# A change to a kernel

A Trainium2 kernel in raw Bass. Each change is traced through the code before it is run; then its result is given, and at the end why.

## The kernel

This version passes the check below. Parts that the changes do not touch are left out, as marked.

~~~python
from contextlib import ExitStack
import concourse.bass as bass
# ... lines 3 to 8 stand in the diff
P = 128
D = 64
K = 3
A = 3
TN = 125
LN_EPS = 1e-5
SIGMA_EPS = 1e-14
def gnn_kernel(nc, x, src, dst, attr, g, mu, sigma, root_w, bias, w_self1, w_neigh1, b1,
               w_self2, w_neigh2, b2, out):
    N = x.shape[0]
    E = src.shape[0]
    NT = N // TN
    NB = E // P
    CH = 125
    BC = NB // CH
    SB = 5
    NS = BC // SB
# ... lines 26 to 33 stand in the diff
            return ctx.enter_context(nc.sbuf_tensor(name, shape, dt))
        def ps(name, shape):
# ... lines 36 to 57 stand in the diff
        pidx = sb("pidx", [P, 1])
        ident = sb("ident", [P, P])
        later = sb("later", [P, P])
        tile_base = sb("tile_base", [P, NT])
        span = sb("span", [P, 2])
        spi = sb("spi", [P, 2], I32)
        sq_t = sb("sq_t", [P, 2])
# ... lines 65 to 72 stand in the diff
        w2 = sb("w2", [P, D])
        rcount = sb("rcount", [P, NT])
# ... lines 75 to 80 stand in the diff
        s_src = sem("s_src")
        s_attr = sem("s_attr")
        s_const = sem("s_const")
# ... lines 84 to 90 stand in the diff
        s_wt = sem("s_wt")
        s_wp = sem("s_wp")
# ... lines 93 to 126 stand in the diff
            last = 2 * D if n == 0 else 0
            def group(c, s, i):
                if n:
                    own = 0 if n == 1 else 2 * D
                    act.wait_ge(passes[n]["done"], 1)
                    act.wait_ge(e["tr"], c + 1)
                    act.copy(cat[0:TN, s, :, 0:D],
                             acc[0:TN, bass.ds(c * GT, GT), own:own + D]).then_inc(e["cata"], 1)
                act.wait_ge(e["tr"], c + 3)
# ... lines 136 to 142 left out
            if n == 0:
                act.wait_ge(e["finv"], 1)
                act.activation(f[:, :, 2 * D:3 * D], f[:, :, 0:D], ACT.Silu).then_inc(e["fina"], 1)
            if n != 1:
                act.wait_ge(e["finv"], 2)
                act.activation(f[:, :, D:2 * D], f[:, :, 0:D], ACT.Square).then_inc(e["fina"], 1)
                act.wait_ge(e["finv"], 3)
                act.activation(stat[0:TN, 2, :], stat[0:TN, 1, :], ACT.Sqrt, bias=eps_t[0:TN, :],
                               scale=1.0 / D).then_inc(e["fina"], 1)
        def epilogue_dve(dve, n, link):
            e, m = epis[n], passes[n]
# ... lines 154 to 160 stand in the diff
                dve.wait_ge(e["tr"], c + 1)
                if n == 0:
                    nc.vector.tensor_tensor(cat[0:TN, s, :, 0:K * D], acc[0:TN, bass.ds(c * GT, GT), 0:K * D],
                                            rc[:, :, None].broadcast_to([TN, GT, K * D]), ALU.mult).then_inc(e["catv"], 1)
                    dve.wait_ge(e["tr"], c + 3)
                    nc.vector.tensor_copy(catT[:, s, 1], ptr[s][1][:, 0:GT * TN].rearrange("p (t q) -> p t q", t=GT)).then_inc(e["evv"], 1)
                else:
                    nc.vector.tensor_tensor(cat[0:TN, s, :, D:2 * D], acc[0:TN, bass.ds(c * GT, GT), D:2 * D],
                                            rc[:, :, None].broadcast_to([TN, GT, D]), ALU.mult).then_inc(e["catv"], 1)
# ... lines 170 to 179 left out
                nc.vector.tensor_scalar(c, c, 0.0, None, ALU.max).then_inc(e["fin"], 1)
# ... lines 181 to 184 left out
                nc.vector.tensor_tensor(a, a, b, ALU.add).then_inc(e["finv"], 1)
                dve.wait_ge(e["fina"], 1)
                link(nc.vector.tensor_tensor(a, b, c, ALU.add))
            else:
                link(nc.vector.tensor_tensor(a, a, b, ALU.add))
                dve.sem_inc(e["finv"], 1)
            link(nc.vector.tensor_reduce(stat[0:TN, 0, :], a, AX_X, ALU.add))
            link(nc.vector.tensor_scalar(stat[0:TN, 0, :], stat[0:TN, 0, :], 1.0 / D, None, ALU.mult))
            nc.vector.tensor_tensor(a, a, stat[0:TN, 0, :, None].broadcast_to([TN, NT, D]), ALU.subtract).then_inc(e["finv"], 1)
            dve.wait_ge(e["fina"], 2 if n == 0 else 1)
            dve.wait_ge(e["finv"], 2)
            nc.vector.tensor_reduce(stat[0:TN, 1, :], b, AX_X, ALU.add).then_inc(e["finv"], 1)
# ... lines 197 to 202 stand in the diff
            sp.dma_start(dst_nat.bitcast(I32), nat(dst)).then_inc(s_load, 16)
            sp.dma_start(attr_nat.rearrange("p e a -> p (e a)"),
                         attr.rearrange("(q e) a -> q (e a)", q=CH)).then_inc(s_attr, 16)
            sp.dma_start(src_nat.bitcast(I32), nat(src)).then_inc(s_src, 16)
            for h in range(2):
                sp.dma_start(w0[h * D:(h + 1) * D, 0, :], g[:, h * D:(h + 1) * D]).then_inc(s_wt, 16)
            sp.dma_start(w0[0:D, 1, :], g[:, 2 * D:3 * D]).then_inc(s_wt, 16)
            sp.dma_start(w0[D:P, 1, :], root_w).then_inc(s_wt, 16)
# ... lines 211 to 216 stand in the diff
                sp.wait_ge(e["tr"], c + 1)
                sp.wait_ge(e["keep"], c + 1)
                sp.dma_start(cat[0:TN, s, :, 3 * D:4 * D],
                             xg[:, bass.ds(c * GT, GT), :]).then_inc(e[f"x{s}"], 16)
# ... lines 221 to 228 stand in the diff
        @block.gpsimd
        def _(pool):
            nc.gpsimd.iota(iota[:], pattern=[[1, P]], base=0, channel_multiplier=0,
                           allow_small_or_imprecise_dtypes=True).then_inc(s_const, 1)
            nc.gpsimd.iota(pidx[:], pattern=[[1, 1]], base=0, channel_multiplier=1,
# ... lines 234 to 254 stand in the diff
            act.dma_start(musig[:, 1, :], sigma.rearrange("k a -> (k a)").partition_broadcast(P)).then_inc(s_pre, 16)
            for j, b in enumerate((bias, b1, b2)):
                act.dma_start(bias_t[:, j, :], b.partition_broadcast(P)).then_inc(s_wt, 16)
            act.wait_ge(s_attr, 16)
            act.wait_ge(s_v, 1)
            for j in range(K * A):
                if j:
                    act.wait_ge(s_sq, 2 * j)
                act.activation(sq_nat, attr_nat[:, :, j % A], ACT.Square,
# ... lines 264 to 318 stand in the diff
                def group(c, s, i):
                    if n:
                        pe.wait_ge(e["cata"], c + 1)
                    else:
                        pe.wait_ge(e[f"x{s}"], 16 * (i + 1))
                    pe.wait_ge(e["catv"], c + 1)
                    for h in range(len(weights)):
                        for t in range(GT):
                            mm = pe.transpose(ptr[s][h][:, t * TN:(t + 1) * TN],
# ... lines 328 to 333 left out
                    for t in range(GT):
                        for h in range(len(weights)):
                            mm = pe.matmul(pout[s][0:TN, t * D:(t + 1) * D], catT[:, s, h, t, :], weights[h],
# ... lines 337 to 340 left out
        def _(dve):
            chain = [0]
            def link(ins):
                chain[0] += 1
                ins.then_inc(s_v, 1)
                dve.wait_ge(s_v, chain[0])
# ... lines 347 to 351 left out
            dve.wait_ge(s_const, 3)
            nc.vector.tensor_scalar(consts[:, 2, :], consts[:, 1, :], SIGMA_EPS, -2.0, ALU.add, ALU.mult)
            nc.vector.memset(eps_t[:], LN_EPS)
            link(nc.vector.tensor_scalar(ident[:], iota[:], pidx[:, 0:1], None, ALU.is_equal))
            nc.vector.reciprocal(consts[:, 3, :], consts[:, 2, :])
            link(nc.vector.tensor_scalar(later[:], iota[:], pidx[:, 0:1], None, ALU.is_gt))
            dve.wait_ge(s_load, 16)
# ... lines 359 to 364 stand in the diff
                if a == 0:
                    nc.vector.tensor_scalar(w_nat[:, k, :], sq_nat, consts[0:CH, 3, j:j + 1], None,
                                            ALU.mult).then_inc(s_sq, 1)
# ... lines 368 to 373 stand in the diff
            link(nc.vector.tensor_scalar(sq_t[0:CH], span[0:CH], 1.0 / TN, None, ALU.mult))
            link(nc.vector.tensor_copy(spi[0:CH], sq_t[0:CH]))
            link(nc.vector.tensor_copy(sq_t[0:CH], spi[0:CH]))
            for _ in range(1):
                link(nc.vector.scalar_tensor_tensor(fix[0:CH], sq_t[0:CH], float(TN), span[0:CH], ALU.mult, ALU.is_gt))
# ... lines 379 to 382 left out
            link(nc.vector.tensor_copy(win[0:CH, 0:1], sq_t[0:CH, 0:1]))
            link(nc.vector.tensor_tensor(win[0:CH, 1:2], sq_t[0:CH, 1:2], sq_t[0:CH, 0:1], ALU.subtract))
            nc.vector.tensor_scalar(win[0:CH, 1:2], win[0:CH, 1:2], 1.0, None, ALU.add).then_inc(s_wp, 1)
            for n, (f, k, m) in enumerate(evs):
# ... lines 387 to 424 stand in the diff
                        for t in range(NS):
                            nc.vector.tensor_tensor(
                                onehot[:, t, :, 0:TN],
# ... lines 428 to 445 stand in the diff
def kernel(**inputs):
    import numpy as np
    import concourse.bacc as bacc
    from concourse.bass_utils import run_bass_kernel_spmd
    nc = bacc.Bacc("TRN2", target_bir_lowering=False, num_devices=1)
    arrays, args = {}, []
    for name in _INS:
        a = np.ascontiguousarray(inputs[name])
        arrays[f"in_{name}"] = a
        args.append(nc.dram_tensor(f"in_{name}", a.shape, mybir.dt.from_np(a.dtype), kind="ExternalInput").ap())
    shape = arrays["in_x"].shape
    args.append(nc.dram_tensor("out", shape, F32, kind="ExternalOutput").ap())
# ... lines 458 to 460 left out
~~~

## The check

Each version is built for the chip and then run in the instruction-level simulator with its race detector on. The run must end, and the outputs must be finite and agree with the reference within bounds. A version can fail by a data race, a semaphore race, a deadlock, NaN or inf, wrong values, a read of memory that it has not written, or a refusal by the build. The simulator fills memory that was never written with NaN and refuses most reads of bytes that still belong to an earlier tile. The race detector takes semaphore waits and drains, with what follows from them, as order. Queue order serves between TensorE's matmuls and transposes, except in the row-tile case below; on another engine it does not order a compute instruction's write after an earlier compute instruction's read, whatever the distance. It also counts as data races, when nothing orders them, two engines on one PSUM bank and 32-partition quadrant, reads included; two matmuls from different row tiles of one tiling mode into one bank and quadrant; and two Pool instructions in which different Q7 cores both read or both write the same 16 partitions, the cores being counted from each operand's start partition. A wait on an engine's compute instruction covers its earlier compute instructions. Most reads of SBUF or PSUM bytes last written under another tensor's name are refused, padding included.

## Change 1, to the kernel above

~~~diff
--- before.py
+++ after.py
@@ -3,6 +3,9 @@
 from concourse import mybir
 F32 = mybir.dt.float32
 I32 = mybir.dt.int32
+I16 = mybir.dt.int16
+F16 = mybir.dt.float16
+BF16 = mybir.dt.bfloat16
 ALU = mybir.AluOpType
 ACT = mybir.ActivationFunctionType
 AX_X = mybir.AxisListType.X
@@ -26,8 +29,29 @@
     GT = 4
     NG = NT // GT
     assert NT * TN == N and NB * P == E and CH * BC == NB and NS * SB == BC and NG * GT == NT
+    PC = 50
+    PB = PC * BC
+    PAD = 3
+    GN = 5
+    TG = TN // GN
+    PAIRS = CH // 2
+    GP = 21
+    NGT = TN * GP
+    SQ = N // TN
+    CW = SQ * GN
+    KEY = 512
+    EXACT = 2048
+    SAFE = EXACT // (2 * P)
+    HALF = SQ // 2
+    MOST = 60
+    STORED = MOST + -(-2 * PAIRS // TG)
+    LP = (CH - PC) // 2
+    assert CW <= KEY and NGT >= PAIRS * (TG * NT // PAIRS + 2) and (LP + 1) * 2 > CH - PC
     AW = K * D + 1
     table1 = nc.dram_tensor("table_x1", [N, D], F32).ap()
+    w_dram = nc.dram_tensor("edge_weights", [P, K, NB], F32).ap()
+    group_dram = nc.dram_tensor("group_table", [2, NGT], I32).ap()
+    counts = nc.dram_tensor("counts", [STORED, TN, SQ, P], F16).ap()
     table2 = nc.dram_tensor("table_h", [N, D], F32).ap()
     with ExitStack() as ctx:
         def sb(name, shape, dt=F32):
@@ -36,22 +60,50 @@
             return ctx.enter_context(nc.psum_tensor(name, shape, F32))
         def sem(name):
             return ctx.enter_context(nc.semaphore(name))
-        src_col = sb("src_col", [P, NB], I32)
-        dst_col = sb("dst_col", [P, NB])
-        w_col = sb("w_col", [P, K, NB])
+        src_col = sb("src_col", [P, NB], I16)
+        dst_col = sb("dst_col", [P, NB], I16)
+        w_now = sb("w_now", [P, 2, K, BC])
+        key_col = sb("key_col", [P, PB + PAD])
+        sp_col = sb("sp_col", [P, PB + PAD])
         acc = sb("acc", [P, NT, AW])
         gath = sb("gath", [P, 2, BC, D])
-        wgath = sb("wgath", [P, BC, AW])
+        wide = sb("wide", [P, SQ * K * D // 2])
+        wgath = wide[:, 0:BC * AW].rearrange("p (b a) -> p b a", b=BC)
+        w_col = wide[:, 0:K * NB].rearrange("p (k b) -> p k b", k=K)
+        split = wide[:].bitcast(BF16).rearrange("p (s k d) -> p s k d", s=SQ, k=K)
+        tile_a = sb("tile_a", [P, SQ, P], F16)
+        cell_oh = sb("cell_oh", [P, 2, KEY], F16)
+        sp_oh = sb("sp_oh", [P, 2, P], F16)
+        iota_h = sb("iota_h", [P, KEY], F16)
+        zero_h = sb("zero_h", [P, P], F16)
+        key_base = sb("key_base", [P, 1])
+        group_first = sb("group_first", [P, GP + 1])
+        below = sb("below", [P, GP + 1])
+        gtab = sb("gtab", [P, 3, GP])
+        gtab_i = sb("gtab_i", [P, 2, GP], I32)
+        cell_max = sb("cell_max", [P, 2])
+        bad_col = sb("bad_col", [P, 1])
+        row = sb("row", [1, 3, P])
+        num = sb("num", [1, 8])
+        num_i = sb("num_i", [1, 8], I32)
+        dense_sum = sb("dense_sum", [P, D])
         onehot = sb("onehot", [P, NS, SB, P])
         idx = sb("idx", [P, 2, BC], I32)
         local = sb("local", [P, BC])
         acc_flat = acc[:].rearrange("p t a -> p (t a)")
         attr_nat = acc_flat[0:CH, 0:A * BC * P].rearrange("p (e a) -> p e a", a=A)
         w_nat = acc_flat[0:CH, A * BC * P:2 * A * BC * P].rearrange("p (k e) -> p k e", k=K)
-        dst_nat = wgath[:].rearrange("p b a -> p (b a)")[0:CH, 0:BC * P]
-        src_nat = gath[:].rearrange("p s b d -> p (s b d)")[0:CH, 0:BC * P]
+        ab = tile_a[:].rearrange("p s d -> p (s d)").bitcast(F32)
+        dst_nat = ab[0:CH, 0:BC * P]
+        src_nat = ab[0:CH, BC * P:2 * BC * P]
         sq_nat = onehot[:].rearrange("p n b c -> p (n b c)")[0:CH, 0:BC * P]
-        assert 2 * A * BC * P <= NT * AW and BC * P <= BC * AW
+        t_nat = [wide[0:CH, j * BC * P:(j + 1) * BC * P] for j in range(3)]
+        gflat = gath[:].rearrange("p s b d -> p (s b d)")
+        first_dst = gflat[0:TN, 0:PB]
+        unused = gflat[0:TN, BC * P // 2:BC * P // 2 + PB]
+        group_tab = acc[TN:TN + 1].rearrange("o t a -> o (t a)")[:, 0:2 * NGT].bitcast(I32) \
+            .rearrange("o (j g) -> o j g", j=2)
+        assert 2 * A * BC * P <= NT * AW and PB <= BC * P // 2
         musig = sb("musig", [P, 2, K * A])
         consts = sb("consts", [P, 4, K * A])
         iota = sb("iota", [P, P])
@@ -65,8 +117,9 @@
         fix = sb("fix", [P, 2])
         win = sb("win", [P, 2])
         win_tab = sb("win_tab", [1, 3, P], I32)
-        cat = sb("cat", [P, 2, GT, 2 * P])
-        catT = sb("catT", [P, 2, 2, GT, TN])
+        cat = wide[:, 0:2 * GT * 2 * P].rearrange("p (s t c) -> p s t c", s=2, t=GT)
+        catT = onehot[:].rearrange("p n b c -> p (n b c)")[:, 0:4 * GT * TN] \
+            .rearrange("p (s h t q) -> p s h t q", s=2, h=2, t=GT)
         bias_t = sb("bias_t", [P, 3, D])
         w0 = sb("w0", [P, 2, D])
         w1 = sb("w1", [P, D])
@@ -75,6 +128,7 @@
         stat = sb("stat", [P, 4, NT])
         eps_t = sb("eps_t", [P, 1])
         sums = ps("sums", [P, 512])
+        cells = ps("cells", [P, 512])
         ptr = [[ps(f"ptr{s}{h}", [P, 512]) for h in range(2)] for s in range(2)]
         pout = [ps(f"pout{s}", [P, 512]) for s in range(2)]
         s_load = sem("s_load")
@@ -84,7 +138,21 @@
         s_pre = sem("s_pre")
         s_sq = sem("s_sq")
         s_wexp = sem("s_wexp")
-        s_nat = [sem(f"s_nat{f}") for f in range(5)]
+        s_nat = [sem(f"s_nat{f}") for f in range(7)]
+        s_wdram = sem("s_wdram")
+        s_first = sem("s_first")
+        s_gdram = sem("s_gdram")
+        s_gtab = sem("s_gtab")
+        s_base = sem("s_base")
+        s_cready = sem("s_cready")
+        s_cused = sem("s_cused")
+        s_cells = sem("s_cells")
+        s_evac = sem("s_evac")
+        s_aout = sem("s_aout")
+        s_cmax = sem("s_cmax")
+        s_start = sem("s_start")
+        s_flag = sem("s_flag")
+        s_high = sem("s_high")
         s_tr = sem("s_tr")
         s_evv = sem("s_evv")
         s_eva = sem("s_eva")
@@ -93,34 +161,46 @@
         s_tab = sem("s_tab")
         s_v = sem("s_v")
         s_table = sem("s_table")
-        passes = []
-        for p in range(3):
-            passes.append({k: sem(f"s{p}_{k}") for k in (
-                "idx", "gath0", "gath1", "gfree", "wg", "local", "oh", "ohused", "added", "done")})
-        epis = []
-        for p in range(3):
-            epis.append({k: sem(f"e{p}_{k}") for k in (
-                "x0", "x1", "cata", "catv", "tr", "eva", "evv", "mm", "z", "keep", "fin", "finv", "fina", "seq")})
+        common = ("idx", "gath0", "gath1", "gfree", "local", "oh", "ohused", "added")
+        sage = ("done", "a0", "a1", "afree0", "afree1", "dense", "split", "splitv")
+        passes = [{k: sem(f"s{p}_{k}") for k in common + more} for p, more in enumerate((
+            ("wg", "w0", "w1", "done"), sage, sage, (), ()))]
+        common = ("catv", "tr", "eva", "mm", "z", "fin")
+        epis = [{k: sem(f"e{p}_{k}") for k in common + more} for p, more in enumerate((
+            ("x0", "x1", "evv", "keep", "finv", "fina"), ("cata",), ("cata", "finv", "fina")))]
         s_out = sem("s_out")
         s_tick = sem("s_tick")
         block = ctx.enter_context(nc.Block())
-        FIELDS = 5
+        FIELDS = 7
         EV = [(k, min(4, BC - k)) for k in range(0, BC, 4)]
         evs = [(f, k, m) for f in range(FIELDS) for k, m in EV]
-        nats = [src_nat, dst_nat] + [w_nat[:, k, :] for k in range(K)]
-        cols = [src_col[:], dst_col[:]] + [w_col[:, k, :] for k in range(K)]
+        nats = [src_nat, dst_nat, t_nat[2][0:PC], t_nat[0][0:PC]] + [w_nat[:, k, :] for k in range(K)]
+        cols = [src_col[:], dst_col[:], key_col[:, 0:PB], sp_col[:, 0:PB]] + [w_col[:, k, :] for k in range(K)]
+        firsts = [pout[0], pout[1], cells]
         banks = [ptr[0][0], ptr[0][1], ptr[1][0], ptr[1][1]]
-        def pairs(eng, n, body):
+        def pairs(eng, n, body, after=None):
             with eng.Fori(0, n // 2, 1) as i:
                 body(i * 2, 0, i)
                 body(i * 2 + 1, 1, i)
+                if after:
+                    after()
             if n % 2:
                 body(n - 1, 0, n // 2)
+        def counter(eng, name):
+            r = eng.alloc_register(name)
+            eng.reg_mov(r, 0)
+            return r
+        def within(v, lo, hi, why):
+            return nc.s_assert_within(v, lo, hi, skip_runtime_bounds_check_because=why)
+        def number(eng, j, lo, hi):
+            return eng.value_load(num_i[0:1, j:j + 1], min_val=lo, max_val=hi)
+        T_N, Q2, Q3, BAD = range(4)
         tables = [x, table1, table2]
         def evacuate(eng, n, f, k, m, done):
             eng.wait_ge(s_tr, n + 1)
             o = cols[f].rearrange("p (q k) -> p k q", k=BC)[:, k:k + m, :]
-            i = banks[n % 4][:, 0:m * CH].rearrange("p (k q) -> p k q", k=m)
+            nq = nats[f].shape[0]
+            i = banks[n % 4][:, 0:m * nq].rearrange("p (k q) -> p k q", k=m)
             (eng.copy if eng is nc.scalar else eng.tensor_copy)(o, i).then_inc(done, 1)
         def epilogue_act(act, n):
             e = epis[n]
@@ -154,7 +234,7 @@
             if n == 0:
                 link(nc.vector.tensor_scalar(rcount[0:TN, :], acc[0:TN, :, K * D], 1.0, None, ALU.max))
                 link(nc.vector.reciprocal(rcount[0:TN, :], rcount[0:TN, :]))
-            for free in ("tr", "z", "keep"):
+            for free in ("tr", "z", "keep")[:3 if n == 0 else 2]:
                 dve.sem_inc(e[free], 2)
             def group(c, s, i):
                 rc = rcount[0:TN, bass.ds(c * GT, GT)]
@@ -197,6 +277,36 @@
             dve.wait_ge(e["fina"], 3 if n == 0 else 2)
             link(nc.vector.reciprocal(stat[0:TN, 3, :], stat[0:TN, 2, :]))
             nc.vector.tensor_tensor(a, a, stat[0:TN, 3, :, None].broadcast_to([TN, NT, D]), ALU.mult).then_inc(e["fin"], 1)
+        def load_counts(sp, m):
+            sp.wait_ge(s_flag, 2)
+            with sp.If(number(sp, BAD, 0, 1) < 1):
+                sp.wait_ge(m["split"], 1)
+                n = number(sp, T_N, 1, MOST)
+                with sp.Fori(0, n, 1) as t:
+                    for h in range(2):
+                        sp.wait_ge(m[f"afree{h}"], t + 1)
+                        sp.dma_start(tile_a[0:TN, h * HALF:(h + 1) * HALF, :],
+                                     counts[bass.ds(t, 1), :, h * HALF:(h + 1) * HALF, :]
+                                     .rearrange("o p s d -> (o p) s d")).then_inc(m[f"a{h}"], 16)
+        def split_act(act, n):
+            m = passes[n + 1]
+            feat = (acc[0:TN, :, 0:D], acc[0:TN, :, 2 * D:3 * D])[n]
+            rest = acc[0:TN, :, D:2 * D]
+            act.wait_ge(epis[n]["fin"], 1)
+            act.sem_inc(m["split"], 1)
+            for k in range(K):
+                if k:
+                    act.wait_ge(m["splitv"], k)
+                act.copy(split[0:TN, :, k, :], feat if k == 0 else rest).then_inc(m["split"], 1)
+        def split_dve(n, link):
+            m, e = passes[n], nc.vector
+            feat = (acc[0:TN, :, 0:D], acc[0:TN, :, 2 * D:3 * D])[n - 1]
+            rest = acc[0:TN, :, D:2 * D]
+            for k in range(K - 1):
+                e.wait_ge(m["split"], k + 2)
+                e.tensor_tensor(rest, feat if k == 0 else rest, split[0:TN, :, k, :], ALU.subtract).then_inc(m["splitv"], 1)
+                e.wait_ge(m["splitv"], k + 1)
+            e.wait_ge(m["split"], K + 1)
         @block.sync
         def _(sp):
             nat = lambda a: a.rearrange("(q e) -> q e", q=CH)
@@ -211,6 +321,19 @@
             for t, a, b in ((w1, w_self1, w_neigh1), (w2, w_self2, w_neigh2)):
                 sp.dma_start(t[0:D, :], a).then_inc(s_wt, 16)
                 sp.dma_start(t[D:P, :], b).then_inc(s_wt, 16)
+            sp.wait_ge(s_evv, (len(evs) + 1) // 2)
+            sp.wait_ge(s_eva, len(evs) // 2)
+            sp.dma_start(w_dram, w_col).then_inc(s_wdram, 16)
+            sp.wait_ge(s_gtab, 1)
+            for j in range(2):
+                sp.dma_start(group_dram[j].rearrange("(q g) -> q g", q=TN), gtab_i[0:TN, j, :]).then_inc(s_gdram, 16)
+            sp.wait_ge(s_gdram, 32)
+            sp.dma_start(group_tab, group_dram.rearrange("(o j) g -> o j g", o=1)).then_inc(s_gdram, 16)
+            sp.wait_ge(s_wdram, 16)
+            def load_w(c, s, i):
+                sp.wait_ge(passes[0]["gfree"], c + 1)
+                sp.dma_start(w_now[:, s], w_dram[:, :, bass.ds(c * BC, BC)]).then_inc(passes[0][f"w{s}"], 16)
+            pairs(sp, CH, load_w)
             xg = x.rearrange("(t p) d -> p t d", p=TN)
             e = epis[0]
             def load_x(c, s, i):
@@ -221,8 +344,10 @@
             pairs(sp, NG, load_x)
             sp.wait_ge(epis[0]["fin"], 1)
             sp.dma_start(table1.rearrange("(t p) d -> p t d", p=TN), acc[0:TN, :, 0:D]).then_inc(s_table, 16)
+            load_counts(sp, passes[1])
             sp.wait_ge(epis[1]["fin"], 1)
             sp.dma_start(table2.rearrange("(t p) d -> p t d", p=TN), acc[0:TN, :, 2 * D:3 * D]).then_inc(s_table, 16)
+            load_counts(sp, passes[2])
             sp.wait_ge(epis[2]["fin"], 1)
             sp.dma_start(out.rearrange("(t p) d -> p t d", p=TN), acc[0:TN, :, 0:D]).then_inc(s_out, 16)
             sp.wait_ge(s_out, 16)
@@ -234,21 +359,29 @@
                            allow_small_or_imprecise_dtypes=True).then_inc(s_const, 1)
             nc.gpsimd.iota(tile_base[:], pattern=[[TN, NT]], base=0, channel_multiplier=0,
                            allow_small_or_imprecise_dtypes=True).then_inc(s_const, 1)
-            pool.wait_ge(s_const, 3)
-            for n, m in enumerate(passes):
-                if n:
-                    pool.wait_ge(s_table, 16 * n)
+            nc.gpsimd.iota(group_first[0:TN, :], pattern=[[GN, GP + 1]], base=0, channel_multiplier=GN * GP,
+                           allow_small_or_imprecise_dtypes=True).then_inc(s_const, 1)
+            nc.gpsimd.iota(iota_h[:], pattern=[[1, KEY]], base=0, channel_multiplier=0,
+                           allow_small_or_imprecise_dtypes=True).then_inc(s_const, 1)
+            def gather_chunks(m, n, first, many):
                 def gather(c, s, i):
+                    pool.wait_ge(m["gfree"], c + 1)
+                    pool.sem_inc(s_tick, 1)
+                    nc.gpsimd.tensor_copy(idx[:, s, :], src_col[:, bass.ds((c + first) * BC, BC)]).then_inc(m["idx"], 1)
                     pool.wait_ge(m["idx"], c + 1)
-                    pool.sem_inc(s_tick, 1)
-                    pool.wait_ge(m["gfree"], c + 1)
                     pool.sem_inc(s_tick, 1)
                     for b in range(BC):
                         pool.indirect_dma_start(
                             out=gath[:, s, b, :], out_offset=None, in_=tables[n],
                             in_offset=bass.IndirectOffsetOnAxis(ap=idx[:, s, b:b + 1], axis=0),
                         ).then_inc(m[f"gath{s}"], 16)
-                pairs(pool, CH, gather)
+                pairs(pool, many, gather)
+            gather_chunks(passes[0], 0, 0, CH)
+            for n in (1, 2):
+                pool.wait_ge(s_table, 16 * n)
+                with pool.If(number(pool, BAD, 0, 1) > 0):
+                    gather_chunks(passes[2 + n], n, 0, PC)
+                gather_chunks(passes[n], n, PC, CH - PC)
         @block.scalar
         def _(act):
             act.dma_start(musig[:, 0, :], mu.rearrange("k a -> (k a)").partition_broadcast(P)).then_inc(s_pre, 16)
@@ -264,55 +397,140 @@
                                bias=consts[0:CH, 0, j:j + 1]).then_inc(s_sq, 1)
             act.wait_ge(s_sq, 2 * K * A)
             for k in range(K):
-                act.activation(w_nat[:, k, :], w_nat[:, k, :], ACT.Exp).then_inc(s_nat[2 + k], 1)
+                act.activation(w_nat[:, k, :], w_nat[:, k, :], ACT.Exp).then_inc(s_nat[4 + k], 1)
             for n, (f, k, m) in enumerate(evs):
                 if n % 2:
                     evacuate(act, n, f, k, m, s_eva)
             act.wait_ge(s_evv, (len(evs) + 1) // 2)
             act.wait_ge(s_eva, len(evs) // 2)
-            for n, m in enumerate(passes):
-                def copy_idx(c, s, i):
-                    act.wait_ge(m["gfree"], c + 1)
-                    act.copy(idx[:, s, :], src_col[:, bass.ds(c * BC, BC)]).then_inc(m["idx"], 1)
-                pairs(act, CH, copy_idx)
+            act.wait_ge(s_start, 1)
+            column, tile_no, group_no = (counter(act, x) for x in ("column", "tile_no", "group_no"))
+            def store_groups():
+                q2 = number(act, Q2, 1, NGT // PAIRS)
+                with act.Fori(0, q2, 1):
+                    g = within(act.snap(group_no), 0, NGT, "as many groups as PAIRS * q2")
+                    j = within(act.snap(column), 0, TN - GN, "cleared at the end of a tile")
+                    act.wait_ge(s_cells, g + 1)
+                    act.copy(tile_a[0:TN, :, bass.ds(j, GN)],
+                             cells[0:TN, 0:CW].rearrange("p (s j) -> p s j", j=GN)).then_inc(s_evac, 1)
+                    act.reg_add(group_no, group_no, 1)
+                    act.reg_add(column, column, GN)
+                    with act.If(j >= TN - GN):
+                        t = within(act.snap(tile_no), 0, STORED - 1, "as many tiles as groups / TG")
+                        act.wait_ge(s_evac, g + 2)
+                        act.dma_start(counts[bass.ds(t, 1)].rearrange("o p s d -> (o p) s d"),
+                                      tile_a[0:TN]).then_inc(s_aout, 16)
+                        act.wait_ge(s_aout, t * 16 + 16)
+                        act.reg_mov(column, 0)
+                        act.reg_add(tile_no, tile_no, 1)
+            with act.Fori(0, PAIRS, 1):
+                store_groups()
+            for n in range(3):
                 epilogue_act(act, n)
+                if n < 2:
+                    split_act(act, n)
         @block.tensor
         def _(pe):
             pe.wait_ge(s_v, 4)
+            pe.wait_ge(s_nat[1], 1)
+            for k in range(BC):
+                t = pe.matmul(firsts[k // 10][0:TN, k % 10 * PC:(k % 10 + 1) * PC],
+                              dst_nat[0:PC, k * P:k * P + 1].broadcast_to([PC, TN]), ident[0:PC, 0:PC],
+                              start=True, stop=True)
+            t.then_inc(s_first, 1)
             for n, (f, k, m) in enumerate(evs):
                 if k == 0:
                     pe.wait_ge(s_nat[f], 1)
                 if n >= 4:
                     pe.wait_ge(s_eva if n % 2 else s_evv, (n - 4) // 2 + 1)
                 for j in range(m):
-                    t = pe.transpose(banks[n % 4][:, j * CH:(j + 1) * CH],
-                                     nats[f][:, (k + j) * P:(k + j + 1) * P], ident[0:CH, 0:CH])
+                    nq = nats[f].shape[0]
+                    t = pe.transpose(banks[n % 4][:, j * nq:(j + 1) * nq],
+                                     nats[f][:, (k + j) * P:(k + j + 1) * P], ident[0:nq, 0:nq])
                 t.then_inc(s_tr, 1)
             pe.wait_ge(s_wp, 1)
-            for j, (c, r) in enumerate(((0, ident), (1, ident), (1, later))):
-                t = pe.matmul(sums[0:1, j * P:j * P + CH], win[0:CH, c:c + 1], r[0:CH, 0:CH], start=True, stop=True)
+            for o, c, r in ((sums[0:1, 0:P], win[0:CH, 0:1], ident), (sums[0:1, P:2 * P], win[0:CH, 1:2], ident),
+                            (sums[0:1, 2 * P:3 * P], win[0:CH, 1:2], later), (sums[0:1, 3 * P:4 * P], sq_t[0:CH, 1:2], ident),
+                            (cells[0:1, 0:P], span[0:CH, 0:1], ident), (cells[0:1, P:2 * P], span[0:CH, 1:2], ident),
+                            (cells[0:1, 2 * P:3 * P], bad_col[0:CH, :], ident)):
+                t = pe.matmul(o[:, 0:CH], c, r[0:CH, 0:CH], start=True, stop=True)
             t.then_inc(s_wp, 1)
             pe.wait_ge(s_tab, 1)
-            for n, m in enumerate(passes):
+            windows, adds, pair_no, group_no, tile_no = (
+                counter(pe, x) for x in ("pe_windows", "pe_adds", "pe_pairs", "pe_groups", "pe_tiles"))
+            def sum_chunks(m, n, first, number_of, after=None):
                 width = AW if n == 0 else D
+                pe.reg_mov(windows, 0)
+                pe.reg_mov(adds, 0)
                 def chunk(c, s, i):
-                    many = pe.value_load(win_tab[0:1, 1, bass.ds(c, 1)], min_val=1, max_val=NT)
-                    before = pe.value_load(win_tab[0:1, 2, bass.ds(c, 1)], min_val=0, max_val=NT * CH)
-                    with pe.Fori(0, many, 1) as w:
-                        k = before + w
+                    many = pe.value_load(win_tab[0:1, 1, bass.ds(c + first, 1)], min_val=1, max_val=NT)
+                    with pe.Fori(0, many, 1):
+                        w = within(pe.snap(windows), 0, NT * CH, "windows so far")
                         if n:
                             pe.wait_ge(m[f"gath{s}"], 16 * BC * (i + 1))
-                        pe.wait_ge(m["added"], k + 1)
+                        pe.wait_ge(m["added"], within(pe.snap(adds), 0, NT * CH, "sums so far") + 1)
                         for t in range(NS):
                             if n == 0:
                                 pe.wait_ge(m["wg"], c * NS + t + 1)
-                            pe.wait_ge(m["oh"], k * NS + t + 1)
+                            pe.wait_ge(m["oh"], w * NS + t + 1)
                             for b in range(SB):
                                 moving = wgath[:, t * SB + b, :] if n == 0 else gath[:, s, t * SB + b, :]
                                 mm = pe.matmul(sums[0:TN, 0:width], onehot[:, t, b, 0:TN], moving,
                                                start=(t == 0 and b == 0), stop=(t == NS - 1 and b == SB - 1))
                             mm.then_inc(m["ohused"], 1)
-                pairs(pe, CH, chunk)
+                        pe.reg_add(windows, windows, 1)
+                        pe.reg_add(adds, adds, 1)
+                pairs(pe, number_of, chunk, after)
+            pe.wait_ge(s_gdram, 48)
+            pe.wait_ge(s_start, 1)
+            def count_groups():
+                q2 = number(pe, Q2, 1, NGT // PAIRS)
+                with pe.Fori(0, q2, 1):
+                    g = within(pe.snap(group_no), 0, NGT - 1, "as many groups as PAIRS * q2")
+                    n2 = pe.value_load(group_tab[0:1, 1, bass.ds(g, 1)], min_val=1, max_val=PB)
+                    pe.wait_ge(s_evac, g + 1)
+                    pe.wait_ge(s_cready, within(pe.snap(pair_no), 0, PB + NGT, "pairs so far") * 4 + 2)
+                    pe.matmul(cells[0:TN, 0:CW], zero_h[:, 0:TN], iota_h[:, 0:CW], start=True, stop=False)
+                    with pe.Fori(0, n2, 1):
+                        k = within(pe.snap(pair_no), 0, PB + NGT, "pairs so far")
+                        for u in range(2):
+                            pe.wait_ge(s_cready, k * 4 + 2 * u + 2)
+                            pe.matmul(cells[0:TN, 0:CW], sp_oh[:, u, 0:TN], cell_oh[:, u, 0:CW],
+                                      start=False, stop=False).then_inc(s_cused, 1)
+                        pe.reg_add(pair_no, pair_no, 1)
+                    pe.matmul(cells[0:TN, 0:CW], zero_h[:, 0:TN], iota_h[:, 0:CW],
+                              start=False, stop=True).then_inc(s_cells, 1)
+                    pe.reg_add(group_no, group_no, 1)
+            for n in range(3):
+                m = passes[n]
+                def dense_tiles():
+                    q3 = number(pe, Q3, 1, NT // LP + 2)
+                    tiles = number(pe, T_N, 0, MOST)
+                    with pe.Fori(0, q3, 1):
+                        t = within(pe.snap(tile_no), 0, NT, "tiles so far")
+                        with pe.If(t < tiles):
+                            pe.wait_ge(m["split"], 4)
+                            pe.wait_ge(m["added"], within(pe.snap(adds), 0, NT * CH, "sums so far") + 1)
+                            for h in range(2):
+                                pe.wait_ge(m[f"a{h}"], t * 16 + 16)
+                                for q in range(HALF * h, HALF * h + HALF):
+                                    mm = pe.matmul(cells[:, 0:K * D], tile_a[0:TN, q, :], split[0:TN, q, :, :],
+                                                   start=(q == 0), stop=(q == SQ - 1))
+                                mm.then_inc(m[f"afree{h}"], 1)
+                            pe.reg_add(adds, adds, 1)
+                            pe.reg_add(tile_no, tile_no, 1)
+                if n == 0:
+                    sum_chunks(m, n, 0, CH, count_groups)
+                    pe.wait_ge(m["done"], 1)
+                    pe.wait_ge(s_evac, within(pe.snap(group_no), 0, NGT, "groups so far") + 1)
+                    pe.matmul(cells[0:1, 0:TN], cell_max[0:TN, 0:1], ident[0:TN, 0:TN],
+                              start=True, stop=True).then_inc(s_high, 1)
+                else:
+                    pe.wait_ge(s_flag, 2)
+                    with pe.If(number(pe, BAD, 0, 1) > 0):
+                        sum_chunks(passes[2 + n], n, 0, PC)
+                    pe.reg_mov(tile_no, 0)
+                    sum_chunks(m, n, PC, CH - PC, dense_tiles)
                 e = epis[n]
                 pe.wait_ge(s_wt, 16 * 11)
                 weights = [[w0[:, 0, :], w0[:, 1, :]], [w1[:]], [w2[:]]][n]
@@ -359,6 +577,24 @@
             nc.vector.tensor_copy(dst_nat, dst_nat.bitcast(I32)).then_inc(s_nat[1], 1)
             dve.wait_ge(s_src, 16)
             nc.vector.tensor_copy(src_nat, src_nat.bitcast(I32)).then_inc(s_nat[0], 1)
+            d0, d1, d2 = (t[0:PC] for t in t_nat)
+            whole = d1.bitcast(I16)[:, 0:BC * P]
+            dve.wait_ge(s_nat[1], 1)
+            dve.wait_ge(s_nat[0], 1)
+            v, w = dst_nat[0:PC], src_nat[0:PC]
+            link(nc.vector.tensor_scalar(whole, v, 0.25, 1.0 / GN, ALU.add, ALU.mult))
+            link(nc.vector.scalar_tensor_tensor(d0, whole, -float(GN), v, ALU.mult, ALU.add))
+            link(nc.vector.tensor_scalar(d0, d0, 0.0, None, ALU.is_lt))
+            link(nc.vector.tensor_tensor(d2, whole, d0, ALU.subtract))
+            link(nc.vector.scalar_tensor_tensor(d2, d2, float(KEY - GN), v, ALU.mult, ALU.add))
+            link(nc.vector.tensor_scalar(whole, w, 0.25, 1.0 / TN, ALU.add, ALU.mult))
+            link(nc.vector.scalar_tensor_tensor(d0, whole, -float(TN), w, ALU.mult, ALU.add))
+            link(nc.vector.scalar_tensor_tensor(d2, whole, float(GN), d2, ALU.mult, ALU.add))
+            link(nc.vector.tensor_scalar(d1, d0, 0.0, None, ALU.is_lt))
+            link(nc.vector.scalar_tensor_tensor(d2, d1, -float(GN), d2, ALU.mult, ALU.add))
+            link(nc.vector.scalar_tensor_tensor(d0, d1, float(TN), d0, ALU.mult, ALU.add))
+            for f in (2, 3):
+                dve.sem_inc(s_nat[f], 1)
             for j in range(K * A):
                 k, a = divmod(j, A)
                 dve.wait_ge(s_sq, 2 * j + 1)
@@ -368,6 +604,24 @@
                 else:
                     nc.vector.scalar_tensor_tensor(w_nat[:, k, :], sq_nat, consts[0:CH, 3, j:j + 1],
                                                    w_nat[:, k, :], ALU.mult, ALU.add).then_inc(s_sq, 1)
+            fall = sq_nat[:, 0:BC * P - 1]
+            link(nc.vector.tensor_tensor(fall, dst_nat[:, 0:BC * P - 1], dst_nat[:, 1:BC * P], ALU.is_gt))
+            link(nc.vector.tensor_reduce(bad_col[0:CH], fall, AX_X, ALU.max))
+            dve.wait_ge(s_first, 1)
+            for j in range(0, BC, 10):
+                c = min(10, BC - j) * PC
+                nc.vector.tensor_copy(first_dst[:, j * PC:j * PC + c], firsts[j // 10][0:TN, 0:c])
+            dve.wait_ge(s_const, 5)
+            link(nc.vector.memset(gtab[:], 0.0))
+            for j in range(GP + 1):
+                link(nc.vector.tensor_scalar(unused, first_dst, group_first[0:TN, j:j + 1], None, ALU.is_lt,
+                                             ALU.add, accum_out=below[0:TN, j:j + 1]))
+            link(nc.vector.tensor_scalar(below[0:TN, :], below[0:TN, :], -1.0, 0.0, ALU.add, ALU.max))
+            lo_b, hi_b = below[0:TN, 0:GP], below[0:TN, 1:GP + 1]
+            link(nc.vector.tensor_tensor(gtab[0:TN, 1, :], hi_b, lo_b, ALU.subtract))
+            link(nc.vector.tensor_scalar(gtab[0:TN, 1, :], gtab[0:TN, 1, :], 0.5, 1.1, ALU.mult, ALU.add))
+            link(nc.vector.tensor_copy(gtab_i[0:TN, 0, :], lo_b))
+            nc.vector.tensor_copy(gtab_i[0:TN, 1, :], gtab[0:TN, 1, :]).then_inc(s_gtab, 1)
             dve.wait_ge(s_nat[1], 1)
             nc.vector.tensor_reduce(span[0:CH, 0:1], dst_nat, AX_X, ALU.min)
             link(nc.vector.tensor_reduce(span[0:CH, 1:2], dst_nat, AX_X, ALU.max))
@@ -387,38 +641,95 @@
                 if n % 2 == 0:
                     evacuate(dve, n, f, k, m, s_evv)
             dve.wait_ge(s_wp, 2)
-            nc.vector.tensor_copy(win_tab[0:1, :, 0:CH], sums[0:1, 0:3 * P].rearrange("o (j c) -> o j c", j=3)[:, :, 0:CH]).then_inc(s_tab, 1)
+            link(nc.vector.tensor_copy(win_tab[0:1, :, 0:CH],
+                                       sums[0:1, 0:3 * P].rearrange("o (j c) -> o j c", j=3)[:, :, 0:CH]))
+            link(nc.vector.tensor_copy(row[0:1, :, 0:CH],
+                                       cells[0:1, 0:3 * P].rearrange("o (j c) -> o j c", j=3)[:, :, 0:CH]))
+            link(nc.vector.tensor_reduce(num[0:1, 4:5], sums[0:1, 3 * P:3 * P + PC], AX_X, ALU.max))
+            link(nc.vector.tensor_scalar(num[0:1, 0:1], num[0:1, 4:5], 1.0, None, ALU.add))
+            link(nc.vector.tensor_scalar(num[0:1, 7:8], num[0:1, 0:1], float(MOST), None, ALU.is_gt))
+            link(nc.vector.tensor_scalar(num[0:1, 0:1], num[0:1, 0:1], float(MOST), None, ALU.min))
+            link(nc.vector.tensor_scalar(num[0:1, 1:2], num[0:1, 0:1], float(TG) / PAIRS, 1.3, ALU.mult, ALU.add))
+            link(nc.vector.tensor_scalar(num[0:1, 2:3], num[0:1, 0:1], 1.0 / LP, 1.3, ALU.mult, ALU.add))
+            link(nc.vector.tensor_tensor(row[0:1, 0, 0:CH - 1], row[0:1, 1, 0:CH - 1], row[0:1, 0, 1:CH], ALU.is_gt))
+            link(nc.vector.tensor_reduce(num[0:1, 5:6], row[0:1, 0, 0:CH - 1], AX_X, ALU.max))
+            link(nc.vector.tensor_reduce(num[0:1, 6:7], row[0:1, 2, 0:CH], AX_X, ALU.max))
+            link(nc.vector.tensor_tensor(num[0:1, 3:4], num[0:1, 5:6], num[0:1, 6:7], ALU.max))
+            link(nc.vector.tensor_tensor(num[0:1, 3:4], num[0:1, 3:4], num[0:1, 7:8], ALU.max))
+            link(nc.vector.tensor_copy(num_i[0:1, 0:3], num[0:1, 0:3]))
+            nc.vector.tensor_copy(num_i[0:1, 3:4], num[0:1, 3:4]).then_inc(s_tab, 1)
             dve.wait_ge(s_tab, 1)
             dve.wait_ge(s_evv, (len(evs) + 1) // 2)
             dve.wait_ge(s_eva, len(evs) // 2)
-            for n, m in enumerate(passes):
+            nc.vector.memset(key_col[:, PB:PB + PAD], -1.0)
+            nc.vector.memset(sp_col[:, PB:PB + PAD], 0.0)
+            nc.vector.memset(tile_a[:, :, TN:P], 0.0)
+            nc.vector.memset(zero_h[:], 0.0)
+            nc.vector.memset(key_base[:], 0.0)
+            link(nc.vector.memset(cell_max[:], 0.0))
+            dve.sem_inc(s_start, 1)
+            dve.sem_inc(s_evac, 1)
+            dve.sem_inc(s_cused, 2)
+            dve.sem_inc(s_base, 1)
+            dve.sem_inc(s_cmax, 1)
+            dve.wait_ge(s_gdram, 48)
+            dve.wait_ge(s_wdram, 16)
+            adds, windows, pair_no, group_no, tile_no, high_no = (
+                counter(dve, x) for x in ("adds", "windows", "pairs", "groups", "tiles", "high"))
+            def one_hots():
+                q2 = number(dve, Q2, 1, NGT // PAIRS)
+                with dve.Fori(0, q2, 1):
+                    g = within(dve.snap(group_no), 0, NGT - 1, "as many groups as PAIRS * q2")
+                    b0 = dve.value_load(group_tab[0:1, 0, bass.ds(g, 1)], min_val=0, max_val=PB - 1)
+                    n2 = dve.value_load(group_tab[0:1, 1, bass.ds(g, 1)], min_val=1, max_val=PB)
+                    dve.wait_ge(s_base, g + 1)
+                    with dve.Fori(0, n2, 1) as j:
+                        k = within(dve.snap(pair_no), 0, PB + NGT, "pairs so far")
+                        for u in range(2):
+                            b = within(b0 + j * 2 + u, 0, PB + PAD - 1, "the last block of a group, and two more")
+                            dve.wait_ge(s_cused, k * 2 + u + 1)
+                            nc.vector.tensor_scalar(sp_oh[:, u, 0:TN], iota_h[:, 0:TN], sp_col[:, bass.ds(b, 1)],
+                                                    None, ALU.is_equal).then_inc(s_cready, 1)
+                            nc.vector.tensor_scalar(cell_oh[:, u, 0:CW], iota_h[:, 0:CW], key_base[:],
+                                                    key_col[:, bass.ds(b, 1)], ALU.add, ALU.is_equal).then_inc(s_cready, 1)
+                        dve.reg_add(pair_no, pair_no, 1)
+                    with dve.If(n2 > SAFE):
+                        h = within(dve.snap(high_no), 0, NGT, "at most one to a group") * 2
+                        dve.wait_ge(s_cells, g + 1)
+                        dve.wait_ge(s_cmax, h + 1)
+                        nc.vector.tensor_reduce(cell_max[0:TN, 1:2], cells[0:TN, 0:CW], AX_X, ALU.max).then_inc(s_cmax, 1)
+                        dve.wait_ge(s_cmax, h + 2)
+                        nc.vector.tensor_tensor(cell_max[0:TN, 0:1], cell_max[0:TN, 0:1], cell_max[0:TN, 1:2],
+                                                ALU.max).then_inc(s_cmax, 1)
+                        dve.reg_add(high_no, high_no, 1)
+                    dve.wait_ge(s_cready, within(dve.snap(pair_no), 0, PB + NGT, "pairs so far") * 4)
+                    nc.vector.tensor_scalar(key_base[:], key_base[:], float(KEY), None, ALU.add).then_inc(s_base, 1)
+                    dve.reg_add(group_no, group_no, 1)
+            def add_chunks(m, n, first, number_of, after=None):
                 lo, width = (0, AW) if n == 0 else (D, D)
-                if n == 0:
-                    nc.vector.memset(wgath[:, :, K * D:AW], 1.0)
-                for _ in range(2):
-                    dve.sem_inc(m["gfree"], 1)
-                nc.vector.memset(acc[0:TN, :, lo:lo + width], 0.0).then_inc(m["added"], 1)
+                dve.reg_mov(windows, 0)
+                dve.reg_mov(adds, 0)
+                dve.sem_inc(m["gfree"], 2)
+                dve.sem_inc(m["added"], 1)
                 def chunk(c, s, i):
-                    first = dve.value_load(win_tab[0:1, 0, bass.ds(c, 1)], min_val=0, max_val=NT - 1)
-                    many = dve.value_load(win_tab[0:1, 1, bass.ds(c, 1)], min_val=1, max_val=NT)
-                    before = dve.value_load(win_tab[0:1, 2, bass.ds(c, 1)], min_val=0, max_val=NT * CH)
+                    tile0 = dve.value_load(win_tab[0:1, 0, bass.ds(c + first, 1)], min_val=0, max_val=NT - 1)
+                    many = dve.value_load(win_tab[0:1, 1, bass.ds(c + first, 1)], min_val=1, max_val=NT)
                     if n == 0:
+                        dve.wait_ge(m[f"w{s}"], 16 * (i + 1))
                         dve.wait_ge(m[f"gath{s}"], 16 * BC * (i + 1))
                         for t in range(NS):
                             sl = slice(t * SB, (t + 1) * SB)
-                            w = w_col[:, :, bass.ds(c * BC + t * SB, SB)].rearrange("p k b -> p b k")
-                            wg = nc.vector.tensor_tensor(
+                            w = w_now[:, s, :, sl].rearrange("p k b -> p b k")
+                            nc.vector.tensor_tensor(
                                 wgath[:, sl, 0:K * D].rearrange("p b (k d) -> p b k d", k=K),
                                 gath[:, s, sl, :][:, :, None, :].broadcast_to([P, SB, K, D]),
-                                w[:, :, :, None].broadcast_to([P, SB, K, D]), ALU.mult)
-                            wg.then_inc(m["wg"], 1)
-                        dve.wait_ge(m["wg"], NS * (c + 1))
+                                w[:, :, :, None].broadcast_to([P, SB, K, D]), ALU.mult).then_inc(m["wg"], 1)
+                        dve.wait_ge(m["wg"], c * NS + NS)
                         dve.sem_inc(m["gfree"], 1)
                     with dve.Fori(0, many, 1) as w:
-                        k = before + w
-                        tile = nc.s_assert_within(first + w, 0, NT - 1,
-                                                  skip_runtime_bounds_check_because="first + many <= NT")
-                        nc.vector.tensor_scalar(local[:], dst_col[:, bass.ds(c * BC, BC)],
+                        k = within(dve.snap(windows), 0, NT * CH, "windows so far")
+                        tile = within(tile0 + w, 0, NT - 1, "tile0 + many <= NT")
+                        nc.vector.tensor_scalar(local[:], dst_col[:, bass.ds((c + first) * BC, BC)],
                                                 tile_base[:, bass.ds(tile, 1)], None,
                                                 ALU.subtract).then_inc(m["local"], 1)
                         dve.wait_ge(m["local"], k + 1)
@@ -428,18 +739,61 @@
                                 iota[:, None, 0:TN].broadcast_to([P, SB, TN]),
                                 local[:, t * SB:(t + 1) * SB, None].broadcast_to([P, SB, TN]),
                                 ALU.is_equal).then_inc(m["oh"], 1)
-                        dve.wait_ge(m["ohused"], NS * (k + 1))
-                        dve.wait_ge(m["added"], k + 1)
+                        dve.wait_ge(m["ohused"], k * NS + NS)
+                        dve.wait_ge(m["added"], within(dve.snap(adds), 0, NT * CH, "sums so far") + 1)
                         a = acc[0:TN, bass.ds(tile, 1), lo:lo + width].rearrange("p t d -> p (t d)")
                         nc.vector.tensor_tensor(a, sums[0:TN, 0:width], a, ALU.add).then_inc(m["added"], 1)
+                        dve.reg_add(windows, windows, 1)
+                        dve.reg_add(adds, adds, 1)
                     if n:
-                        dve.wait_ge(m["added"], before + many + 1)
+                        dve.wait_ge(m["ohused"], within(dve.snap(windows), 0, NT * CH, "windows so far") * NS)
                         dve.sem_inc(m["gfree"], 1)
-                pairs(dve, CH, chunk)
-                total = dve.value_load(win_tab[0:1, 2, CH - 1:CH], min_val=0, max_val=NT * CH) + \
-                    dve.value_load(win_tab[0:1, 1, CH - 1:CH], min_val=1, max_val=NT)
-                dve.wait_ge(m["added"], total + 1)
+                pairs(dve, number_of, chunk, after)
+                dve.wait_ge(m["added"], within(dve.snap(adds), 0, NT * CH, "sums so far") + 1)
+            for n in range(3):
+                m = passes[n]
+                def dense_adds():
+                    q3 = number(dve, Q3, 1, NT // LP + 2)
+                    tiles = number(dve, T_N, 0, MOST)
+                    with dve.Fori(0, q3, 1):
+                        t = within(dve.snap(tile_no), 0, NT, "tiles so far")
+                        with dve.If(t < tiles):
+                            tile = within(t, 0, NT - 1, "below tiles")
+                            dve.wait_ge(m["afree1"], t + 2)
+                            dve.wait_ge(m["added"], within(dve.snap(adds), 0, NT * CH, "sums so far") + 1)
+                            nc.vector.tensor_reduce(dense_sum[0:TN, :],
+                                                    cells[0:TN, 0:K * D].rearrange("p (k d) -> p d k", k=K),
+                                                    AX_X, ALU.add).then_inc(m["dense"], 1)
+                            dve.wait_ge(m["dense"], t + 1)
+                            a = acc[0:TN, bass.ds(tile, 1), D:2 * D].rearrange("p t d -> p (t d)")
+                            nc.vector.tensor_tensor(a, a, dense_sum[0:TN, :], ALU.add).then_inc(m["added"], 1)
+                            dve.reg_add(adds, adds, 1)
+                            dve.reg_add(tile_no, tile_no, 1)
+                if n == 0:
+                    link(nc.vector.memset(wgath[:, :, K * D:AW], 1.0))
+                    link(nc.vector.memset(acc[0:TN, :, :], 0.0))
+                    add_chunks(m, n, 0, CH, one_hots)
+                else:
+                    split_dve(n, link)
+                    link(nc.vector.memset(acc[0:TN, :, D:2 * D], 0.0))
+                    for h in range(2):
+                        dve.sem_inc(m[f"afree{h}"], 1)
+                    with dve.If(number(dve, BAD, 0, 1) > 0):
+                        add_chunks(passes[2 + n], n, 0, PC)
+                    dve.reg_mov(tile_no, 0)
+                    add_chunks(m, n, PC, CH - PC, dense_adds)
                 dve.sem_inc(m["done"], 1)
+                if n == 0:
+                    dve.wait_ge(s_high, 1)
+                    link(nc.vector.tensor_reduce(num[0:1, 5:6], cells[0:1, 0:TN], AX_X, ALU.max))
+                    link(nc.vector.scalar_tensor_tensor(num[0:1, 3:4], num[0:1, 5:6], float(EXACT), num[0:1, 3:4],
+                                                        ALU.is_gt, ALU.max))
+                    link(nc.vector.tensor_scalar(num[0:1, 6:7], num[0:1, 3:4], -1.0, 1.0, ALU.mult, ALU.add))
+                    link(nc.vector.tensor_tensor(num[0:1, 0:1], num[0:1, 0:1], num[0:1, 6:7], ALU.mult))
+                    nc.vector.tensor_copy(num_i[0:1, 0:1], num[0:1, 0:1]).then_inc(s_flag, 1)
+                    dve.wait_ge(s_flag, 1)
+                    link(nc.vector.tensor_copy(num_i[0:1, 3:4], num[0:1, 3:4]))
+                    dve.sem_inc(s_flag, 1)
                 epilogue_dve(dve, n, link)
 _INS = ["x", "src", "dst", "edge_attr_3", "L0_gnn_g", "L0_gnn_mu", "L0_gnn_sigma", "L0_gnn_root_w", "L0_gnn_bias",
         "L1_gnn_W_self1", "L1_gnn_W_neigh1", "L1_gnn_b1", "L1_gnn_W_self2", "L1_gnn_W_neigh2", "L1_gnn_b2"]
~~~

### Trace

1. Hunks in order.
 - Dtypes I16, F16 and BF16.
 - Constants PC=50, PAD, GN, TG, KEY and so on; DRAM `w_dram`, `group_dram`, `counts`.
 - `src_col`/`dst_col` go to int16. `w_now`, `key_col`, `sp_col`, `wide` (aliased by `wgath`, `w_col`, `split`, `t_nat`, `cat`), `tile_a` (aliased by `dst_nat`, `src_nat`), one-hots, group tables and `num`/`row` are new.
 - `catT` moves into `onehot`, which `sq_nat` also aliases. PSUM gains `cells`.
 - New semaphores, seven fields, helpers, and `load_counts`, `split_act`, `split_dve`.
 - SP stores weights and groups and streams `w_now`. Pool fills `idx` and gathers, partly inside an If. ACT stores count tiles. PE adds first-dst, count and dense matmuls.
 - DVE adds the key arithmetic, the sortedness test `fall`, group counts, flags, one-hots and dense adds.

2. Which sizes hold? `2 * A * BC * P <= NT * AW`, CW <= 512 and NT divisible by 4 fit NT=80, BC=20, used below as an example; the shapes are not printed. Then NB=2500, SQ=80, CW=400, `wide` is 7680 words and `t_nat` needs 3*2560=7680. `w_col` needs 7500, `wgath` 3860, `cat` 2048. `tile_a` seen as fp32 is 5120 words, exactly the two halves. `catT` uses 2000 of the 2560 words of `onehot`. Every view fits.

3. PSUM: `sums`, `cells`, four `ptr`, two `pout` make 8 banks of 2 KiB. Each `firsts` bank takes at most 10*50=500 columns. With BC=20 only the two `pout` banks are used. DVE reads them after `s_first`, while PE works in `ptr` banks. No bank is shared at that moment.

4. Are the keys right? For dst 9999, (9999.25)/5=1999.85 converts to 2000 or 1999. With 2000, d0=-1<0, so 1999 results. Then 1999*507+9999=1023492=512*1999+4, below 2^24. For src the same correction subtracts GN and adds TN. `whole` is int16 in t_nat[1], and it is dead when `d1` is overwritten after linked readers. All eleven operations go through `link`, which waits for each. Values and ordering both hold here.

5. Can evacuating `w_col` destroy t_nat[2] or t_nat[0] before their transposes? Field 4 starts at evacuation 20 and waits `s_tr` 21. TensorE completes matmuls in order, so fields 2 and 3 have been read. Closed by `eng.wait_ge(s_tr, n + 1)`.

6. Next, the loop j=0..8 sharing `sq_nat`. ACT writes `sq_nat` after `s_sq` 2j, and DVE reads it after `dve.wait_ge(s_sq, 2 * j + 1)`.
 - j=0: ACT increments to 1, DVE multiplies and increments to 2.
 - j=4: ACT waits 8 and writes, making 9; DVE reads, making 10.
 - j=8: ACT waits 16 and writes, making 17. DVE passes its wait at 17 and issues the `scalar_tensor_tensor` reading all of `sq_nat`, whose completion makes 18.
 Only ACT waits for 18, in `act.wait_ge(s_sq, 2 * K * A)`.

7. What follows on DVE? `fall = sq_nat[:, 0:BC * P - 1]`, and immediately `link(nc.vector.tensor_tensor(fall, dst_nat[...], dst_nat[...], ALU.is_gt))`. It writes partitions 0..124, words 0..2558 of `onehot`, the very words the j=8 instruction reads. Is there a wait between them? The last one is at 17, which ACT's write meets and which says nothing of DVE's own read. The `link` waits after `fall`, so it cannot order `fall` behind its predecessor. Earlier links are older than the read. The check says queue order outside TensorE does not order a compute instruction's write after an earlier compute instruction's read. This pair is unordered. The Trainium skill's "VectorE: DVE Perf Modes" page warns that the DRAIN does not make a same-engine read-after-write safe.

8. Might another write or overlap remove the conflict? `sq_nat` and `fall` are one tensor at the same offset, no branch surrounds either, and it happens whatever the data is. Nothing removes it.

9. Do other aliases repeat this? `first_dst` and `unused` occupy words 0..999 and 1280..2279 of `gath`. The repeated `unused` writes are linked. Gathers wait `gfree`, raised after those links. `tile_a`'s memset follows the linked span and window work and the evacuation waits. No second instance appears there.

10. Group counting. For g=0, `s_evac`=1 from DVE, and PE waits `s_cready` 2, opens the bank, then waits 2 and 4 for u=0,1. DVE waits `s_cused` 1, 2 at first (seeded with 2), then 3, 4 for the next pair, each behind a matmul. A middle k=100 waits `s_cready` 402, 404 and `s_cused` 201, 202. The group's end waits 4*pairs before `key_base` changes. ACT waits `s_cells` g+1, and PE's next group waits `s_evac` g+2. Each ring moves forward without a cycle.

11. Count tile store: at column 120, ACT waits `s_evac` g+2 (seed plus g+1 copies), sends the DMA and waits `s_aout` 16t+16 before overwriting. SP reads `counts` only after `m["split"]`, which ACT raises after all stores. DRAM order holds.

12. Dense sums: PE starts `cells` for tile t after `added`; DVE waits `afree1` t+2 (seed 1 plus t+1), reduces, and waits `dense` t+1. The next tile waits `added` again, so `cells` and `dense_sum` are both protected. `tile_a` halves reload on `afree` t+1. `split` is rewritten by ACT only after `fin`. The last tile behaves the same way.

13. Flags: `num_i[3]` changes between `s_flag` 1 and 2. SP and PE wait for 2, and Pool waits the table store, which follows the epilogue. PE reads T_N only in later passes. ACT reads only Q2 there. These closed.

14. Weighing: one fault was found, the write of `fall` over `sq_nat` behind DVE's own unfinished j=8 read, with no wait for `s_sq` 18. It arises during setup, on every schedule and before any later stage. The numerics, rings and space otherwise trace well. The forecast is a reported data race on the `onehot` bytes; the remaining doubt is an unseen error elsewhere or whether the race detector flags this adjacent pair.

Verdict before the run: it fails with a data race (chance of passing: 22 in 100).

### Result

The version failed with a data race.

~~~text
RaceCondition: Single-core race (core 0)
WRITE(onehot) without proper synchronization with prior op READ(onehot) which is DVE instruction #29, but this WRITE is only synchronized with DVE instructions through #28.
Prior Instruction I-3730 : DVE TensorScalarPtr wait:S[s_sq]>=17 out=[dt.float32@acc_set+16000:[[19300, 125], [1, 3200]]] in=[dt.float32@onehot_set:[[3200, 125], [1, 3200]], dt.float32@consts_set+35:[[36, 125], [1, 1]], dt.float32@acc_set+16000:[[19300, 125], [1, 3200]]] op0=AluOpType.mult reverse0=False op1=AluOpType.add reverse1=False apply_transpose=False is_tensor_scalar_addr=False is_scalar_tensor_tensor=True is_tensor_tensor_scan=False negate_second_output=False  update:S[s_sq]++1
Current Instruction I-3731 : DVE TensorTensor out=[dt.float32@onehot_set:[[3200, 125], [1, 3199]]] in=[dt.float32@tile_a_set:[[6400, 125], [1, 3199]], dt.float32@tile_a_set+1:[[6400, 125], [1, 3199]]] op=AluOpType.is_gt  update:S[s_v]++1
~~~

## Trying a fix

Step 7 found this: I-3730, waiting `s_sq` 17, is the j=8 `scalar_tensor_tensor` reading `onehot` as `sq_nat`; I-3731 writes `fall`, synchronized only through DVE instruction #28. A repair can wait for I-3730's own increment, `s_sq` 18, before that write. No other printed place repeats it.

~~~diff
--- before.py
+++ after.py
@@ -605,4 +605,5 @@
                     nc.vector.scalar_tensor_tensor(w_nat[:, k, :], sq_nat, consts[0:CH, 3, j:j + 1],
                                                    w_nat[:, k, :], ALU.mult, ALU.add).then_inc(s_sq, 1)
+            dve.wait_ge(s_sq, 2 * K * A)
             fall = sq_nat[:, 0:BC * P - 1]
             link(nc.vector.tensor_tensor(fall, dst_nat[:, 0:BC * P - 1], dst_nat[:, 1:BC * P], ALU.is_gt))
~~~

The nine rounds raise `s_sq` to exactly 18, the last time by the reader itself, so the wait ends and orders `fall` behind it. ACT already waits for the same count, so no cycle arises. One later doubt is data-dependent: with `n2 > SAFE`, DVE and ACT both read `cells` after `s_cells`. Left-out lines and the large untested remainder also weigh, but the printed waits otherwise close. Chance of passing: 66 in 100.

The patched version failed with a data race.

~~~text
PsumBankConflict: PSUM bank conflict (core 0): DVE READ(cells) and the earlier Activation READ(cells) both use PSUM bank 1, partitions 0-31, and nothing orders them: the earlier instruction is Activation instruction #42 and engine DVE is only synchronized with Activation instructions through #41. Two engines may not access one 2048-byte PSUM bank within the same 32-partition quadrant at the same time, reads included and whether or not their bytes overlap (here partitions 0-124 on Activation and 0-124 on DVE): the bank is one single-ported RAM per partition and the hardware does not arbitrate. On trn2 the NEFF runs to completion and NRT reports TRAINIUM_NC_ERROR_TYPE_PSUM_COLLISION (NRT_EXEC_COMPLETED_WITH_ERR, code 1004), a colliding read can return corrupted data and a colliding Activation or DVE write is mostly dropped; measured for every pairing of a PE write, an Activation read or write and a DVE read or write in one block, clean across quadrants and across banks. Order the two with a semaphore wait, or put them on different banks. (neuron-cc's scheduler fences such pairs, in a p
~~~

### A second try, on top of the first

The race on `onehot` is gone; another fault that it hid now shows. The message, cut at its end, names two reads of `cells`: DVE's current one and Activation instruction #42, while DVE is ordered only through #41. When `n2 > SAFE`, `one_hots` waits `s_cells` g+1 and reduces `cells` into `cell_max`. In `store_groups` ACT waits for the same count and copies `cells` into `tile_a`. PE's closing matmul thus releases both engines onto one bank. Change 1 added both reads. A repair can put DVE's read behind that copy: `s_evac` starts at 1 and each copy adds 1, so group g's copy makes g+2. Waiting in DVE's rare branch leaves ACT and PE as they are. The other printed DVE read inside the passes, before `s_flag`, follows `s_high`, for which PE waited on every copy.

~~~diff
--- before.py
+++ after.py
@@ -698,4 +698,5 @@
                         h = within(dve.snap(high_no), 0, NGT, "at most one to a group") * 2
                         dve.wait_ge(s_cells, g + 1)
+                        dve.wait_ge(s_evac, g + 2)
                         dve.wait_ge(s_cmax, h + 1)
                         nc.vector.tensor_reduce(cell_max[0:TN, 1:2], cells[0:TN, 0:CW], AX_X, ALU.max).then_inc(s_cmax, 1)
~~~

At g=0 the seed and one copy make 2, so the reduce follows ACT's read. ACT's copy needs only `s_cells` and its own finished stores, never this DVE branch, so no cycle forms. PE reopens `cells` only after a later `s_cready`, which DVE raises after its reduce completes. ACT's next `s_evac` increment is likewise ordered later. Dense passes and their values have not run yet; that is the remaining risk. Chance of passing: 77 in 100.

The patched version passed the check.

The run confirms that both waits together pass; no chip ran it. Nothing printed shows whether `BAD` was 0, so the pass alone does not show that the dense stages ran. They cure both faults and give up only DVE's overlap with its last `sq_nat` read and with ACT's copy; `s_cells` g + 1 there is now redundant. Besides the read before `s_flag`, `dense_adds` reads `cells` too, after ACT's copies. "Only after a later `s_cready`" fails for the last group, where `done` protects.

## Why change 1 failed

The deciding rule is the check's: queue order outside TensorE does not order a compute instruction's write after an earlier compute instruction's read. Before the change, `sq_nat` was next overwritten by the one-hots. By then ACT had waited for 18 before Exp, and the `s_nat`, `s_tr` and evacuation waits carried that to DVE.

Whether a chip is harmed by the first fault is unclear. The Trainium skill's "VectorE: DVE Perf Modes" page measures a stale read after a write, not a write overtaking an earlier read.

The second fault falls under the check's PSUM rule: two engines on one bank and 32-partition quadrant, reads included, need an order between them. Before the change there was no `cells` bank. The Trainium skill's "PSUM — Partial Sum Buffer" page measures such read pairs as collisions, with wrong data.

The trace in hindsight. The forecast of a data race was right; steps 6 and 7 decided it. The message's row lengths give BC=25 and NT=SQ=100, against the example of step 2.
- Step 3: "only the two `pout` banks are used" holds for its BC=20 but not for the BC=25 that ran, where blocks 20 to 24 go to `cells`.
- Step 5: "evacuation 20" and "`s_tr` 21" fit the example; in the run they are 28 and 29.
- Step 7: "words 0..2558" fits the example; in the run they are 0..3198.
- Step 9: "words 0..999 and 1280..2279" fits the example; in the run they are 0..1249 and 1600..2849.
- Step 14: "one fault was found" misses the ACT and DVE reads of `cells`, which the first try's run reported. Step 10 traced the rings without the `n2 > SAFE` branch, and this data takes it.

The result settles the doubt whether the race detector flags the adjacent pair. The patched version's pass bears out the rings on this data; whether the dense branch was taken is not printed.

To carry over. When a change writes into a scratch view just after a handshake loop, check that a wait covers the loop's last reader, not only its last writer, even on the same DVE queue. When it adds a PSUM access, list the other engines that touch the same bank and quadrant and look for an order with each, above all those released by the same semaphore value, inside conditional branches too.
